# A change to a kernel

A Trainium2 kernel in raw Bass. Each change is traced through the code before it is run; then its result is given, and at the end why.

## The inputs

From the reference program:

~~~python
kernel_name = 'mk_gnn_preln_d1_gnn_r8_22fb17'
_drawn_inputs = setup_inputs
def setup_inputs(seed: int=0):
    np.random.seed(seed)
    _w = jnp.asarray
    def _rec_inputs():
        import jax
        import jax.numpy as jnp
        _gk = jax.random.key(seed)
        x = -0.000202 + 1 * jax.random.normal(jax.random.fold_in(_gk, 1), (12500, 128), jnp.float32)
        src = jax.random.randint(jax.random.fold_in(_gk, 2), (200000,), 0, 12500, jnp.int32)
        dst = jax.random.randint(jax.random.fold_in(_gk, 3), (200000,), 0, 12500, jnp.int32)
        _o = jnp.argsort(dst, stable=True)
        src = src[_o]
        dst = dst[_o]
        edge_attr_32 = 0.000196303 + 1.00016 * jax.random.normal(jax.random.fold_in(_gk, 11), (200000, 32), jnp.float32)
        return (x, src, dst, edge_attr_32)
    x, src, dst, edge_attr_32 = _rec_inputs()
    def _L0_gnn_setup():
        import jax, jax.numpy as jnp
        import numpy as np
        N, E = (6250, 100000)
        D_IN, HID, H, C, E_DIM = (128, 128, 4, 32, 32)
        key = jax.random.key(seed)
        ks = jax.random.split(key, 16)
        def lin(k, fan_in, fan_out):
            return jax.random.normal(k, (fan_in, fan_out), jnp.float32) / np.sqrt(fan_in)
        return {'x': jax.random.normal(ks[0], (N, D_IN), jnp.float32), 'edge_index': jax.random.randint(ks[1], (2, E), 0, N, jnp.int32), 'edge_attr': jax.random.normal(ks[2], (E, E_DIM), jnp.float32), 'Wq': lin(ks[3], D_IN, HID), 'bq': jnp.zeros((HID,), jnp.float32), 'Wk': lin(ks[4], D_IN, HID), 'bk': jnp.zeros((HID,), jnp.float32), 'Wv': lin(ks[5], D_IN, HID), 'bv': jnp.zeros((HID,), jnp.float32), 'We': lin(ks[6], E_DIM, HID), 'Wskip': lin(ks[7], D_IN, HID), 'bskip': jnp.zeros((HID,), jnp.float32), 'W1': lin(ks[8], HID, HID), 'b1': jnp.zeros((HID,), jnp.float32), 'W2': lin(ks[9], HID, HID), 'b2': jnp.zeros((HID,), jnp.float32)}
    _L0_gnn_all = _L0_gnn_setup()
    _L0_gnn_in = {k: v for k, v in _L0_gnn_all.items() if k in ('Wq', 'bq', 'Wk', 'bk', 'Wv', 'bv', 'We', 'Wskip', 'bskip', 'W1', 'b1', 'W2', 'b2')}
    del _L0_gnn_all
    return {'x': x, 'src': src, 'dst': dst, 'edge_attr_32': edge_attr_32, 'L0_gnn_Wq': _L0_gnn_in['Wq'], 'L0_gnn_bq': _L0_gnn_in['bq'], 'L0_gnn_Wk': _L0_gnn_in['Wk'], 'L0_gnn_bk': _L0_gnn_in['bk'], 'L0_gnn_Wv': _L0_gnn_in['Wv'], 'L0_gnn_bv': _L0_gnn_in['bv'], 'L0_gnn_We': _L0_gnn_in['We'], 'L0_gnn_Wskip': _L0_gnn_in['Wskip'], 'L0_gnn_bskip': _L0_gnn_in['bskip'], 'L0_gnn_W1': _L0_gnn_in['W1'], 'L0_gnn_b1': _L0_gnn_in['b1'], 'L0_gnn_W2': _L0_gnn_in['W2'], 'L0_gnn_b2': _L0_gnn_in['b2']}
def setup_inputs(seed=0):
    import zlib
    import numpy as np
    out = dict(_drawn_inputs(seed))
    spreads = {'L0_gnn_bq': (0.0, 0.275),
     'L0_gnn_bk': (0.0, 0.8),
     'L0_gnn_bv': (0.0, 0.1),
     'L0_gnn_bskip': (0.0, 0.1),
     'L0_gnn_b1': (0.0, 0.1),
     'L0_gnn_b2': (0.0, 0.1)}
    factors = {}
    for name, (base, spread) in spreads.items():
        noise = np.random.default_rng([zlib.crc32(name.encode()), seed]).standard_normal(out[name].shape)
        drawn = base * np.exp(spread * noise) if base else spread * noise
        out[name] = jnp.asarray(drawn.astype(out[name].dtype))
    for name, factor in factors.items():
        out[name] = (out[name] * factor).astype(out[name].dtype)
    return out
~~~

## The kernel

This version passes the check below. Parts that the changes do not touch are left out, as marked.

~~~python
from contextlib import ExitStack
import concourse.bass as bass
from concourse import mybir
F32 = mybir.dt.float32
I32 = mybir.dt.int32
ALU = mybir.AluOpType
ACT = mybir.ActivationFunctionType
AX = mybir.AxisListType
EngineType = mybir.EngineType
P = 128
N, E, D, H, A = 12500, 200000, 128, 4, 32
C = D // H
CW = C + 1
NB = -(-N // P)
NT = -(-E // P)
GI = 4
BI = 32
GB = BI // GI
NBATCH = -(-(NT + NB - 1) // BI)
NI = NBATCH * BI
NC = NI // P
NG = NI // GI
SLOTS = 4
RING = 2 * GB
LAG = GB + GB // 2
PAD = 1 << 14
BIG = 1.0e30
SCALE = float(C) ** -0.5
EPS_LN, EPS_SUM = 1e-5, 1e-16
TAIL0 = (NBATCH - 4) * BI - NB
NTAIL = NI - (NBATCH - 4) * BI + NB
CB = 7
NCH = NB // CB
def wait(engine, semaphore, value):
    if not isinstance(value, int) or value > 0:
        engine.wait_ge(semaphore, value)
def wait_apart(engine, reached, *waits):
    for semaphore, value in waits:
        if not isinstance(value, int):
            engine.to_reg(value)
    engine.wait_ge(reached, 1)
    for semaphore, value in waits:
        wait(engine, semaphore, value)
def live(group):
    return not isinstance(group, int) or 0 <= group < NG
def index_and_nodes(nc, x, src, dst, attr, wq, bq, wk, bk, wv, bv, wskip, bskip, dram, qt, acc, ident, brow):
    kv_dram, skip_dram, dst_dram, src_dram, tag_dram, pen_dram, cp_dram, erec_dram, brow_dram, tail_dram = dram
    NQ = 4 * D
    FULL = (NT // P) * P
    REST = E // P - FULL
    LAST = E - (FULL + REST) * P
    with ExitStack() as ctx:
        def sb(name, shape, dt=F32):
            return ctx.enter_context(nc.sbuf_tensor(name, shape, dt))
        def sem(name):
            return ctx.enter_context(nc.semaphore(name))
        flat, used = acc[:].rearrange("p b f -> p (b f)"), [0]
        def part(shape):
            at, size = used[0], shape[0] * shape[1]
            used[0] += size
            return flat[:, at:at + size].rearrange("p (a b) -> p a b", a=shape[0])
        xs = sb("xs", [P, 2, CB, D])
        w4 = sb("w4", [P, NQ])
        bias4 = sb("bias4", [P, NQ])
        stats = sb("stats", [P, 2, CB, 6])
# ... lines 66 to 76 stand in the diff
        si_i = sb("si_i", [P, NC, P], I32)
        di = part([NC, P])
        si = part([NC, P])
        ndl = sb("ndl", [P, NC, P])
        tag = part([NC, P])
        tagp = part([NC, P])
        tagn = part([NC, P])
        lastd = sb("lastd", [P, NC])
        kint = sb("kint", [P, NB], I32)
        kf = sb("kf", [P, NB])
        k128 = sb("k128", [P, NB])
        iint = sb("iint", [P, NC], I32)
        ifl = sb("ifl", [P, NC])
        cmp1 = part([NB, NC])
        cmp2 = part([NC, NB])
        cnt = sb("cnt", [P, NB])
        start = sb("start", [P, NB])
        ones = sb("ones", [P, P])
        bsum = sb("bsum", [P, NC])
        bf = sb("bf", [P, NC])
        b128 = sb("b128", [P, NC])
        tf = sb("tf", [P, NC])
        ti = sb("ti", [P, NC], I32)
        cp = sb("cp", [P, 2, NC])
        cpx = sb("cpx", [NC, 2, 4, H, CW])
        bti = sb("bti", [NC, P], I32)
        cap = sb("cap", [1, 1])
        erec = sb("erec", [P, NC, 4, 2 * BI], I32)
        with ExitStack() as pctx:
            def pb(name, shape):
                return pctx.enter_context(nc.psum_tensor(name, shape, F32))
# ... lines 108 to 113 stand in the diff
            d_in, s_in = sem("d_in"), sem("s_in")
            scratch_out = sem("scratch_out")
            di_in, si_in = sem("di_in"), sem("si_in")
# ... lines 117 to 228 stand in the diff
                done = [0]
                def link(ins):
                    done[0] += 1
                    ins.then_inc(chain, 1)
                    dve.wait_ge(chain, done[0])
                V.memset(eps[:], EPS_LN)
                dve.wait_ge(iotas, 2)
                V.tensor_copy(kf[:], kint[:])
                link(V.tensor_copy(ifl[:], iint[:]))
                dve.wait_ge(d_in, 48)
                V.tensor_copy(lastd[:], dt_i[:, :, P - 1])
                link(V.tensor_scalar(k128[:], kf[:], float(P), None, ALU.mult))
# ... lines 241 to 333 stand in the diff
                V.tensor_copy(bti[:], p_i[0:NC, 0:P]).then_inc(small_sb, 1)
                dve.wait_ge(caps, 2)
                for d in range(2):
                    dve.wait_ge(small_ps, 2 + d)
# ... lines 338 to 367 stand in the diff
                pe.wait_ge(consts, 3)
# ... lines 369 to 400 stand in the diff
    TURNS = NG // UNR
    PENS = H + 1
    STEPS_LEFT = LAG + 1
    with ExitStack() as ctx:
        def sb(name, shape, dt=F32):
            return ctx.enter_context(nc.sbuf_tensor(name, shape, dt))
        def pb(name, shape):
            return ctx.enter_context(nc.psum_tensor(name, shape, F32))
        def sem(name):
            return ctx.enter_context(nc.semaphore(name))
        val = sb("val", [P, RING, GI, H, CW])
# ... lines 412 to 414 left out
        at = sb("at", [P, P])
        st = sb("st", [P, GI, P])
        we4 = sb("we4", [P, GI, D])
        wv = sb("wv", [P, 2, GI, H * CW])
        alpha = sb("alpha", [P, 2, H, BI])
        ex = sb("ex", [P, 2, H, BI])
        erec = sb("erec2", [P, 2, 2 * BI], I32)
# ... lines 422 to 435 left out
        p_e = pb("p_e", [P, 512])
        p_qd = pb("p_qd", [P, 512])
        p_st = pb("p_st", [P, 512])
        p_ag = [pb(f"p_ag{i}", [P, 512]) for i in range(2)]
        p_at = pb("p_at", [P, 512])
        p_al = pb("p_al", [P, 512])
        p_sm = pb("p_sm", [P, 512])
        p_row, p_col, p_m, p_f = p_sm[0:1, 0:P], p_sm[:, P:P + 1], p_sm[0:1, 132:132 + H], p_sm[:, 140:140 + H]
        p_ex = p_al[:, 256:256 + P]
        kv_in = [sem(f"kv_in{i}") for i in range(SLOTS)]
# ... lines 446 to 452 stand in the diff
        al_ps, last_f, row_f, carry_f, z_f, run_f, col_f, cin_f, fwd_done = (
            sem(n) for n in ("al_ps", "last_f", "row_f", "carry_f", "z_f", "run_f", "col_f", "cin_f", "fwd_done"))
        first_b, row_b, z_b, run_b, col_b, cin_b, max_done = (
            sem(n) for n in ("first_b", "row_b", "z_b", "run_b", "col_b", "cin_b", "max_done"))
        diff_done, ext_done, ex_ps, ex_done, m_ps, dm_sub, dm_done, f_ps, f_done = (
            sem(n) for n in ("diff_done", "ext_done", "ex_ps", "ex_done", "m_ps", "dm_sub", "dm_done", "f_ps", "f_done"))
        block = ctx.enter_context(nc.Block())
        def blocks_of(engine, n):
            return nc.values_load_multi_w_load_instructions(
                brow[0:1, bass.ds(GI * n, GI)], engines=[engine], min_val=0, max_val=NB - 1,
# ... lines 463 to 467 left out
        def _(sp):
# ... lines 469 to 481 left out
            def step(turn, s, table, tile0):
# ... lines 483 to 486 left out
                blocks = blocks_of(EngineType.SP, n)
# ... lines 488 to 505 left out
        @block.gpsimd
        def _(pool):
            nc.gpsimd.memset(we4[:], 0.0).then_inc(setup, 1)
            nc.gpsimd.iota(iota_i, pattern=[[1, P]], base=0, channel_multiplier=0).then_inc(setup, 1)
            nc.gpsimd.memset(sel4[:], 0.0).then_inc(setup, 1)
            nc.gpsimd.memset(one[:], 1.0).then_inc(setup, 1)
            nc.gpsimd.memset(zb[:], -BIG).then_inc(setup, 1)
            nc.gpsimd.memset(rf[:], -BIG).then_inc(setup, 1)
            pool.wait_ge(setup, 6)
            nc.gpsimd.tensor_copy(iota_f[:], iota_i).then_inc(setup, 1)
# ... lines 516 to 522 stand in the diff
                batch = ((erec_in[jj], 16 * (turn + 1)),) if s % GB == 0 else ()
                wait_apart(pool, setup, (alpha_done, n - SLOTS + 1), *batch)
                for i in range(GI):
                    t = GI * (s % GB) + i
                    nc.gpsimd.indirect_dma_start(
                        out=kvr[:, s % SLOTS, i, :], out_offset=None, in_=kv_dram,
                        in_offset=bass.IndirectOffsetOnAxis(ap=erec[:, jj, t:t + 1], axis=0)).then_inc(kv_in[s % SLOTS], 16)
            for s in range(UNR):
                step(0, s)
            with pool.Fori(1, TURNS) as turn:
# ... lines 533 to 535 left out
        def _(dve):
            V = nc.vector
            def add_item(turn, s, i, blocks):
# ... lines 539 to 541 left out
                rows = acc[:, bass.ds(blocks[i], 1), :]
# ... lines 543 to 547 left out
                rows = rows.rearrange("p a f -> p (a f)")
                V.tensor_tensor(rows, rows, p_ag[i // 2][:, (i % 2) * 256:(i % 2) * 256 + H * CW], ALU.add).then_inc(acc_done, 1)
            def rescale(turn, s, blocks):
# ... lines 551 to 555 left out
                rows = acc[:, bass.ds(blocks[0], 1), :].rearrange("p a (h c) -> p (a h) c", c=CW)
# ... lines 557 to 610 left out
            def step(turn, s):
# ... lines 612 to 617 left out
                blocks = blocks_of(EngineType.DVE, n - LAG - 1) if live(n - LAG - 1) else None
# ... lines 619 to 648 left out
                if late:
                    add_item(turn, s, 1, blocks)
                softmax(turn, s, 1)
                add_item(turn, s, 3 - late, blocks)
                if here:
                    dve.wait_ge(prod_done, n + 1)
                    if s % GB == 0:
                        wait(dve, al_ps, j - 1)
                    t0 = GI * (s % GB)
                    V.tensor_reduce(alpha[:, jj, :, t0:t0 + GI].rearrange("e h i -> e i h"),
                                    kpart.rearrange("e i (h c) -> e i h c", h=H), axis=AX.X, op=ALU.add).then_inc(alpha_done, 1)
# ... lines 660 to 666 stand in the diff
                for s in range(UNR):
                    step(turn, s)
            for s in range(STEPS_LEFT):
                step(TURNS, s)
        @block.scalar
        def _(act):
            S = nc.scalar
            def one_hots(turn, s):
                n = UNR * turn + s
                if not live(n):
# ... lines 677 to 681 left out
                for i in range(GI):
                    t = BI + GI * (s % GB) + i
                    last = S.activation(onehot[:, slot, i, :], iota_f[:], ACT.Square, bias=erec[:, jj, t:t + 1].bitcast(F32))
# ... lines 685 to 697 left out
            def step(turn, s):
# ... lines 699 to 804 left out
            def step(turn, s):
                softmax(turn, s, 0)
                transposes(turn, s + 1)
                edge_terms(turn, s + 1)
                softmax(turn, s, 1)
                queries(turn, s + 1)
                sums(turn, s - LAG)
                softmax(turn, s, 2)
# ... lines 813 to 826 left out
def output(nc, x, w1, b1, w2, b2, out, dram, acc, ident):
    skip_dram = dram[1]
    WID = 4
    WHOLE = NB // WID
    REST = NB - WHOLE * WID
    BUFS = 4
    TURNS = WHOLE // BUFS
    with ExitStack() as ctx:
        def sb(name, shape, dt=F32):
            return ctx.enter_context(nc.sbuf_tensor(name, shape, dt))
        def sem(name):
            return ctx.enter_context(nc.semaphore(name))
        xs = sb("x3", [P, BUFS, WID, D])
# ... lines 840 to 870 left out
        r0, r1 = WHOLE * WID * P, (NB - 1) * P
# ... lines 872 to 907 left out
            def step(turn, s):
                g = BUFS * turn + s
                w = width(g)
                pool.wait_ge(out_ready, g + 1)
                pool.wait_ge(x_loaded[s], 16 * (turn + 1) + 16 * (w < WID))
                wait(pool, out_stored[s], 16 * turn)
                nc.gpsimd.tensor_tensor(res[:, s, 0:w, :], o[:, s, 0:w, :], xs[:, s, 0:w, :], ALU.add).then_inc(xo_ready, 1)
# ... lines 915 to 952 left out
            def step(turn, s):
                g = BUFS * turn + s
                m = width(g) * P
                act.wait_ge(h1_ps, g + 1)
                S.activation(h1[:, 0:m], p_1[:, 0:m], ACT.Gelu_apprx_tanh, bias=b1s[:, 0:1]).then_inc(h1_sb, 1)
                transposed(g + 1)
                act.wait_ge(h2_ps, g + 1)
                wait(act, y_ps, g)
                S.activation(h2[:, 0:m], p_2[:, 0:m], ACT.Gelu_apprx_tanh, bias=b2s[:, 0:1]).then_inc(h2_sb, 1)
# ... lines 962 to 981 left out
            def step(turn, s):
                g = BUFS * turn + s
                m = width(g) * P
                if m:
                    pe.wait_ge(ot_sb, g + 1)
                    wait(pe, h1_sb, g)
                    T.matmul(p_1[:, 0:m], w1s[:], ot[:, 0:m], start=True, stop=True).then_inc(h1_ps, 1)
                transposes_out(g - 1)
                transposes_in(g + 1, (s + 1) % BUFS)
                if m:
                    pe.wait_ge(h1_sb, g + 1)
                    wait(pe, h2_sb, g)
                    T.matmul(p_2[:, 0:m], w2s[:], h1[:, 0:m], start=True, stop=True).then_inc(h2_ps, 1)
# ... lines 995 to 1006 left out
        acc = ctx.enter_context(nc.sbuf_tensor("acc", [P, NB, H * CW], F32))
        ident = ctx.enter_context(nc.sbuf_tensor("ident", [P, P], F32))
        with ExitStack() as inner:
            qt = inner.enter_context(nc.sbuf_tensor("qt", [P, NB, D], F32))
            brow = inner.enter_context(nc.sbuf_tensor("brow", [1, NI], I32))
# ... lines 1012 to 1035 left out
~~~

## The check

Each version is built for the chip and then run in the instruction-level simulator with its race detector on. The run must end, and the outputs must be finite and agree with the reference within bounds. A version can fail by a data race, a semaphore race, a deadlock, NaN or inf, wrong values, a read of memory that it has not written, or a refusal by the build. The simulator fills memory that was never written with NaN and refuses most reads of bytes that still belong to an earlier tile.

## Change 1, to the kernel above

~~~diff
--- before.py
+++ after.py
@@ -66,11 +66,11 @@
         mv = sb("mv", [P, 2, CB, 2])
         std = sb("std", [P, 2, CB])
         rstd = sb("rstd", [P, 2, CB])
+        shift = sb("shift", [P, 2, CB])
         eps = sb("eps", [P, 1])
         xn = sb("xn", [P, 2, D])
         ht = sb("ht", [P, 2, P])
-        kvs = sb("kvs", [P, 2, CB, 2 * D])
-        sks = sb("sks", [P, 2, CB, D])
+        nodes = sb("nodes", [P, 2, CB, 3 * D])
         dt_i = sb("dt_i", [P, NC, P], I32)
         st_i = sb("st_i", [P, NC, P], I32)
         di_i = sb("di_i", [P, NC, P], I32)
@@ -108,6 +108,7 @@
             p_t = [pb(f"p_t{i}", [P, 512]) for i in range(2)]
             p_q = [pb(f"p_q{i}", [P, NQ]) for i in range(2)]
             p_i = pb("p_i", [P, 512])
+            p_tr = [pb(f"p_tr{i}", [P, 512]) for i in range(2)]
             x_in = [sem(f"x_in{i}") for i in range(2)]
             w_in = sem("w_in")
             stored = [sem(f"stored{i}") for i in range(2)]
@@ -117,112 +118,133 @@
             tag_out, tagp_in, pen_out, idx_out, brow_out, brow_in, tail_out = (
                 sem(n) for n in ("tag_out", "tagp_in", "pen_out", "idx_out", "brow_out", "brow_in", "tail_out"))
             pads, consts, iotas, caps = sem("pads"), sem("consts"), sem("iotas"), sem("caps")
-            chain = sem("index_chain")
-            cnt_ready, count_ps, ti_ready, tag_ready, pen_ready, tagn_pen, cp_ready = (
-                sem(n) for n in ("cnt_ready", "count_ps", "ti_ready", "tag_ready", "pen_ready", "tagn_pen", "cp_ready"))
-            si_f, tr_ps, tr_sb, small_ps, small_sb = (sem(n) for n in ("si_f", "tr_ps", "tr_sb", "small_ps", "small_sb"))
-            stats_done, aggr_done, std_done, rstd_done = (sem(n) for n in ("stats_done", "aggr_done", "std_done", "rstd_done"))
+            chain, table_chain = sem("index_chain"), sem("table_chain")
+            cnt_ready, count_ps, ti_ready, pen_ready, cp_ready = (
+                sem(n) for n in ("cnt_ready", "count_ps", "ti_ready", "pen_ready", "cp_ready"))
+            tables_f, tr_ps, tr_sb, small_ps, small_sb = (sem(n) for n in ("tables_f", "tr_ps", "tr_sb", "small_ps", "small_sb"))
+            stats_done, aggr_done, std_done, rstd_done, shift_done = (
+                sem(n) for n in ("stats_done", "aggr_done", "std_done", "rstd_done", "shift_done"))
             xn_ready, xt_ps, ht_ready, qkvs_ps, qkvs_out = (sem(n) for n in ("xn_ready", "xt_ps", "ht_ready", "qkvs_ps", "qkvs_out"))
             block = pctx.enter_context(nc.Block())
+            PAIRS = NCH // 2
+            MID = 4
+            FIRST = 3
+            TR = -(-NC // 4)
             @block.sync
             def _(sp):
-                sp.dma_start(dt_i[:, 0:NC - 1, :], dst[0:FULL * P].rearrange("(c p e) -> p c e", p=P, e=P)).then_inc(d_in, 16)
-                sp.dma_start(st_i[:, 0:NC - 1, :], src[0:FULL * P].rearrange("(c p e) -> p c e", p=P, e=P)).then_inc(s_in, 16)
-                for i, w in enumerate((wk, wv, wq, wskip)):
-                    sp.dma_start(w4[:, i * D:(i + 1) * D], w).then_inc(w_in, 16)
-                for i, b in enumerate((bk, bv, bq, bskip)):
-                    sp.dma_start(bias4[:, i * D:(i + 1) * D],
-                                 b.rearrange("(a c) -> a c", a=1).broadcast_to([P, D])).then_inc(w_in, 16)
                 def load_x(c, ch):
-                    wait(sp, xn_ready, (c - 1) * CB)
-                    sp.dma_start(xs[:, ch, :, :], x[bass.ds(c * (CB * P), CB * P), :].rearrange("(u p) d -> p u d", p=P)
-                                 ).then_inc(x_in[ch], 16)
+                    for lo, hi in ((0, FIRST), (FIRST, CB)):
+                        wait(sp, xn_ready, (c - 2) * CB + hi)
+                        if isinstance(c, int) and c == NCH - 1 and hi == CB:
+                            hi = CB - 1
+                            sp.dma_start(xs[0:N - r1, ch, hi, :], x[r1:N, :]).then_inc(x_in[ch], 16)
+                        sp.dma_start(xs[:, ch, lo:hi, :], x[bass.ds((c * CB + lo) * P, (hi - lo) * P), :].rearrange("(u p) d -> p u d", p=P)
+                                     ).then_inc(x_in[ch], 16)
                 def store_nodes(c, ch):
                     sp.wait_ge(qkvs_out, (c + 1) * CB)
                     rows = bass.ds(c * (CB * P), CB * P)
-                    sp.dma_start(kv_dram[rows, :].rearrange("(u p) d -> p u d", p=P), kvs[:, ch, :, :]).then_inc(stored[ch], 16)
-                    sp.dma_start(skip_dram[rows, :].rearrange("(u p) d -> p u d", p=P), sks[:, ch, :, :]).then_inc(stored[ch], 16)
-                load_x(0, 0)
-                load_x(1, 1)
+                    sp.dma_start(kv_dram[rows, :].rearrange("(u p) d -> p u d", p=P), nodes[:, ch, :, 0:2 * D]).then_inc(stored[ch], 16)
+                    sp.dma_start(skip_dram[rows, :].rearrange("(u p) d -> p u d", p=P), nodes[:, ch, :, 2 * D:3 * D]).then_inc(stored[ch], 16)
+                r0, r1 = (NB - CB) * P, (NB - 1) * P
+                sp.dma_start(dt_i[:, 0:NC - 1, :], dst[0:FULL * P].rearrange("(c p e) -> p c e", p=P, e=P)).then_inc(d_in, 16)
                 sp.wait_ge(pads, 1)
                 sp.dma_start(dt_i[0:REST, NC - 1, :], dst[FULL * P:(FULL + REST) * P].rearrange("(p e) -> p e", e=P)).then_inc(d_in, 16)
                 sp.dma_start(dt_i[REST:REST + 1, NC - 1, 0:LAST], dst[(FULL + REST) * P:E].rearrange("(p e) -> p e", p=1)).then_inc(d_in, 16)
+                load_x(0, 0)
+                for i, w in enumerate((wk, wv, wskip, wq)):
+                    sp.dma_start(w4[:, i * D:(i + 1) * D], w).then_inc(w_in, 16)
+                for i, b in enumerate((bk, bv, bskip, bq)):
+                    sp.dma_start(bias4[:, i * D:(i + 1) * D],
+                                 b.rearrange("(a c) -> a c", a=1).broadcast_to([P, D])).then_inc(w_in, 16)
+                sp.dma_start(st_i[:, 0:NC - 1, :], src[0:FULL * P].rearrange("(c p e) -> p c e", p=P, e=P)).then_inc(s_in, 16)
                 sp.wait_ge(pads, 2)
                 sp.dma_start(st_i[0:REST, NC - 1, :], src[FULL * P:(FULL + REST) * P].rearrange("(p e) -> p e", e=P)).then_inc(s_in, 16)
                 sp.dma_start(st_i[REST:REST + 1, NC - 1, 0:LAST], src[(FULL + REST) * P:E].rearrange("(p e) -> p e", p=1)).then_inc(s_in, 16)
                 sp.wait_ge(d_in, 48)
                 sp.dma_start(dst_dram.rearrange("(c p) e -> p c e", p=P), dt_i[:]).then_inc(scratch_out, 16)
+                load_x(1, 1)
                 sp.wait_ge(s_in, 48)
                 sp.dma_start(src_dram.rearrange("(c p) e -> p c e", p=P), st_i[:]).then_inc(scratch_out, 16)
-                rows = E - TAIL0 * P
-                sp.dma_start(tail_dram[0:rows, :], attr[TAIL0 * P:E, :]).then_inc(tail_out, 16)
-                sp.dma_start(tail_dram[rows:NTAIL * P, :], attr[0:NTAIL * P - rows, :]).then_inc(tail_out, 16)
-                with sp.Fori(0, NCH // 2 - 2) as it:
+                with sp.Fori(0, PAIRS - 2) as it:
                     for ch in range(2):
                         load_x(2 * it + 2 + ch, ch)
                         store_nodes(2 * it + ch, ch)
-                load_x(NCH - 2, 0)
-                store_nodes(NCH - 4, 0)
-                r0, r1 = (NB - CB) * P, (NB - 1) * P
-                sp.wait_ge(xn_ready, (NCH - 2) * CB)
-                sp.dma_start(xs[:, 1, 0:CB - 1, :], x[r0:r1, :].rearrange("(u p) d -> p u d", p=P)).then_inc(x_in[1], 16)
-                sp.dma_start(xs[0:N - r1, 1, CB - 1, :], x[r1:N, :]).then_inc(x_in[1], 16)
-                store_nodes(NCH - 3, 1)
+                for c in range(NCH - 4, NCH - 2):
+                    load_x(c + 2, c % 2)
+                    store_nodes(c, c % 2)
                 store_nodes(NCH - 2, 0)
                 sp.wait_ge(qkvs_out, NB)
-                for dram_t, s in ((kv_dram, kvs), (skip_dram, sks)):
-                    sp.dma_start(dram_t[r0:r1, :].rearrange("(u p) d -> p u d", p=P), s[:, 1, 0:CB - 1, :]).then_inc(stored[1], 16)
-                    sp.dma_start(dram_t[r1:N, :], s[0:N - r1, 1, CB - 1, :]).then_inc(stored[1], 16)
-                sp.wait_ge(tag_ready, 1)
-                sp.wait_ge(caps, 1)
-                sp.dma_start(tag_dram[1:1 + NI * P].rearrange("(c p e) -> p c e", p=P, e=P), tag).then_inc(tag_out, 16)
-                sp.dma_start(tag_dram[0:1].rearrange("(a e) -> a e", a=1), cap[0:1, 0:1]).then_inc(tag_out, 16)
-                sp.dma_start(tag_dram[1 + NI * P:2 + NI * P].rearrange("(a e) -> a e", a=1), cap[0:1, 0:1]).then_inc(tag_out, 16)
-                sp.wait_ge(tag_out, 48)
-                sp.dma_start(tagp, tag_dram[0:NI * P].rearrange("(c p e) -> p c e", p=P, e=P)).then_inc(tagp_in, 16)
-                sp.dma_start(tagn, tag_dram[2:2 + NI * P].rearrange("(c p e) -> p c e", p=P, e=P)).then_inc(tagp_in, 16)
-                sp.wait_ge(pen_ready, 1)
-                sp.dma_start(pen_dram[:, 0:P].rearrange("(c p) e -> p c e", p=P), tagp).then_inc(pen_out, 16)
-                sp.wait_ge(tagn_pen, 1)
-                sp.dma_start(pen_dram[:, P:P + 1].rearrange("(c p) e -> p c e", p=P), tagn[:, :, P - 1:P],
-                             allow_slow_non_contiguous=True).then_inc(pen_out, 16)
-                sp.wait_ge(small_sb, 1)
-                sp.dma_start(brow_dram.rearrange("(c i) -> c i", c=NC), bti[:]).then_inc(brow_out, 16)
-                sp.wait_ge(brow_out, 16)
-                sp.dma_start(brow[:], brow_dram.rearrange("(a i) -> a i", a=1)).then_inc(brow_in, 16)
-                sp.wait_ge(small_sb, 3)
-                for d in range(2):
-                    sp.dma_start(cp_dram[:, d, :].rearrange("(c q) f -> c q f", q=4),
-                                 cpx[:, d, :, :, :].rearrange("c q h t -> c q (h t)")).then_inc(idx_out, 16)
-                sp.wait_ge(tr_sb, 2 * NC)
-                sp.dma_start(erec_dram.rearrange("j e f -> e j f"), erec[:].rearrange("e c q f -> e (c q) f")).then_inc(idx_out, 16)
-                sp.wait_ge(idx_out, 48)
-                sp.wait_ge(pen_out, 32)
-                sp.wait_ge(brow_in, 16)
-                sp.wait_ge(tail_out, 32)
-                sp.wait_ge(stored[0], 32 * (NCH // 2))
-                sp.wait_ge(stored[1], 32 * (NCH // 2 - 1) + 64)
+                for table, f0, f1 in ((kv_dram, 0, 2 * D), (skip_dram, 2 * D, 3 * D)):
+                    sp.dma_start(table[r0:r1, :].rearrange("(u p) d -> p u d", p=P), nodes[:, 1, 0:CB - 1, f0:f1]).then_inc(stored[1], 16)
+                    sp.dma_start(table[r1:N, :], nodes[0:N - r1, 1, CB - 1, f0:f1]).then_inc(stored[1], 16)
+                sp.wait_ge(stored[0], 32 * PAIRS)
+                sp.wait_ge(stored[1], 32 * (PAIRS - 1) + 64)
             @block.gpsimd
             def _(pool):
-                nc.gpsimd.memset(dt_i[:, NC - 1, :], PAD).then_inc(pads, 1)
-                nc.gpsimd.memset(st_i[:, NC - 1, :], 0).then_inc(pads, 1)
-                nc.gpsimd.memset(ones[:], 1.0).then_inc(consts, 1)
-                nc.gpsimd.memset(ident[:], 0.0).then_inc(consts, 1)
+                G = nc.gpsimd
+                G.memset(dt_i[:, NC - 1, :], PAD).then_inc(pads, 1)
+                G.memset(st_i[:, NC - 1, :], 0).then_inc(pads, 1)
+                G.memset(ones[:], 1.0).then_inc(consts, 1)
+                G.memset(ident[:], 0.0).then_inc(consts, 1)
                 pool.wait_ge(consts, 2)
-                nc.gpsimd.affine_select(out=ident[:], in_=ident[:], compare_op=ALU.not_equal, fill=1.0, base=0,
-                                        pattern=[[-1, P]], channel_multiplier=1).then_inc(consts, 1)
-                nc.gpsimd.iota(kint[:], pattern=[[1, NB]], base=0, channel_multiplier=0).then_inc(iotas, 1)
-                nc.gpsimd.iota(iint[:], pattern=[[P, NC]], base=0, channel_multiplier=1).then_inc(iotas, 1)
-                nc.gpsimd.memset(cap[:, 0:1], -1.0).then_inc(caps, 1)
-                nc.gpsimd.memset(cpx[:], -BIG).then_inc(caps, 1)
+                G.affine_select(out=ident[:], in_=ident[:], compare_op=ALU.not_equal, fill=1.0, base=0,
+                                pattern=[[-1, P]], channel_multiplier=1).then_inc(consts, 1)
+                G.iota(kint[:], pattern=[[1, NB]], base=0, channel_multiplier=0).then_inc(iotas, 1)
+                G.iota(iint[:], pattern=[[P, NC]], base=0, channel_multiplier=1).then_inc(iotas, 1)
+                G.memset(cap[:, 0:1], -1.0).then_inc(caps, 1)
+                G.memset(cpx[:], -BIG).then_inc(caps, 1)
+                rows = E - TAIL0 * P
+                pool.dma_start(tail_dram[0:rows, :], attr[TAIL0 * P:E, :]).then_inc(tail_out, 16)
+                pool.dma_start(tail_dram[rows:NTAIL * P, :], attr[0:NTAIL * P - rows, :]).then_inc(tail_out, 16)
                 pool.wait_ge(ti_ready, 1)
                 pool.wait_ge(scratch_out, 32)
                 for c in range(NC):
                     at = bass.IndirectOffsetOnAxis(ap=ti[:, c:c + 1], axis=0)
-                    nc.gpsimd.indirect_dma_start(out=di_i[:, c, :], out_offset=None, in_=dst_dram, in_offset=at).then_inc(di_in, 16)
+                    G.indirect_dma_start(out=di_i[:, c, :], out_offset=None, in_=dst_dram, in_offset=at).then_inc(di_in, 16)
                 for c in range(NC):
                     at = bass.IndirectOffsetOnAxis(ap=ti[:, c:c + 1], axis=0)
-                    nc.gpsimd.indirect_dma_start(out=si_i[:, c, :], out_offset=None, in_=src_dram, in_offset=at).then_inc(si_in, 16)
+                    G.indirect_dma_start(out=si_i[:, c, :], out_offset=None, in_=src_dram, in_offset=at).then_inc(si_in, 16)
+                pool.wait_ge(di_in, 16 * NC)
+                G.tensor_copy(di, di_i[:]).then_inc(table_chain, 1)
+                pool.wait_ge(table_chain, 1)
+                G.tensor_scalar(tag, di, float(P), None, ALU.mult).then_inc(table_chain, 1)
+                pool.wait_ge(table_chain, 2)
+                G.tensor_tensor(tag, tag, bf[:].unsqueeze(2).broadcast_to([P, NC, P]), ALU.add).then_inc(table_chain, 1)
+                pool.wait_ge(table_chain, 3)
+                pool.wait_ge(caps, 1)
+                pool.dma_start(tag_dram[1:1 + NI * P].rearrange("(c p e) -> p c e", p=P, e=P), tag).then_inc(tag_out, 16)
+                pool.dma_start(tag_dram[0:1].rearrange("(a e) -> a e", a=1), cap[0:1, 0:1]).then_inc(tag_out, 16)
+                pool.dma_start(tag_dram[1 + NI * P:2 + NI * P].rearrange("(a e) -> a e", a=1), cap[0:1, 0:1]).then_inc(tag_out, 16)
+                G.tensor_tensor(ndl[:], b128[:].unsqueeze(2).broadcast_to([P, NC, P]), di, ALU.subtract).then_inc(tables_f, 1)
+                pool.wait_ge(tag_out, 48)
+                pool.dma_start(tagp, tag_dram[0:NI * P].rearrange("(c p e) -> p c e", p=P, e=P)).then_inc(tagp_in, 16)
+                pool.dma_start(tagn, tag_dram[2:2 + NI * P].rearrange("(c p e) -> p c e", p=P, e=P)).then_inc(tagp_in, 16)
+                pool.wait_ge(si_in, 16 * NC)
+                G.tensor_copy(si, si_i[:]).then_inc(tables_f, 1)
+                pool.wait_ge(tagp_in, 32)
+                for i, near in enumerate((tagp, tagn)):
+                    G.tensor_tensor(near, tag, near, ALU.subtract).then_inc(table_chain, 1)
+                    pool.wait_ge(table_chain, 4 + 2 * i)
+                    G.tensor_tensor(near, near, near, ALU.mult).then_inc(table_chain, 1)
+                    pool.wait_ge(table_chain, 5 + 2 * i)
+                    G.tensor_scalar(near, near, 1.0, -BIG, ALU.min, ALU.mult).then_inc(pen_ready, 1)
+                pool.wait_ge(pen_ready, 2)
+                pool.dma_start(pen_dram[:, 0:P].rearrange("(c p) e -> p c e", p=P), tagp).then_inc(pen_out, 16)
+                pool.dma_start(pen_dram[:, P:P + 1].rearrange("(c p) e -> p c e", p=P), tagn[:, :, P - 1:P],
+                               allow_slow_non_contiguous=True).then_inc(pen_out, 16)
+                pool.wait_ge(tr_sb, 2 * TR)
+                pool.dma_start(erec_dram.rearrange("j e f -> e j f"), erec[:].rearrange("e c q f -> e (c q) f")).then_inc(idx_out, 16)
+                pool.wait_ge(small_sb, 3)
+                pool.dma_start(brow_dram.rearrange("(c i) -> c i", c=NC), bti[:]).then_inc(brow_out, 16)
+                for d in range(2):
+                    pool.dma_start(cp_dram[:, d, :].rearrange("(c q) f -> c q f", q=4),
+                                   cpx[:, d, :, :, :].rearrange("c q h t -> c q (h t)")).then_inc(idx_out, 16)
+                pool.wait_ge(brow_out, 16)
+                pool.dma_start(brow[:], brow_dram.rearrange("(a i) -> a i", a=1)).then_inc(brow_in, 16)
+                pool.wait_ge(idx_out, 48)
+                pool.wait_ge(pen_out, 32)
+                pool.wait_ge(brow_in, 16)
+                pool.wait_ge(tail_out, 32)
             @block.vector
             def _(dve):
                 V = nc.vector
@@ -241,93 +263,70 @@
                 link(V.tensor_tensor(cmp1, lastd[:].unsqueeze(1).broadcast_to([P, NB, NC]),
                                      k128[:].unsqueeze(2).broadcast_to([P, NB, NC]), ALU.is_lt))
                 V.tensor_reduce(cnt[:], cmp1, axis=AX.X, op=ALU.add).then_inc(cnt_ready, 1)
+                dve.wait_ge(x_in[0], 32)
+                for u in range(CB):
+                    V.bn_stats(stats[:, 0, u, :], xs[:, 0, u, :]).then_inc(stats_done, 1)
+                for u in range(CB):
+                    dve.wait_ge(stats_done, u + 1)
+                    V.bn_aggr(mv[:, 0, u, :], stats[:, 0, u, :]).then_inc(aggr_done, 1)
                 dve.wait_ge(count_ps, 1)
                 link(V.tensor_tensor(start[:], p_i[:, 0:NB], kf[:], ALU.add))
-                link(V.tensor_tensor(cmp2, start[:].unsqueeze(1).broadcast_to([P, NC, NB]),
-                                     ifl[:].unsqueeze(2).broadcast_to([P, NC, NB]), ALU.is_le))
+                V.tensor_tensor(cmp2, start[:].unsqueeze(1).broadcast_to([P, NC, NB]),
+                                ifl[:].unsqueeze(2).broadcast_to([P, NC, NB]), ALU.is_le).then_inc(chain, 1)
+                done[0] += 1
+                def inverse(c, ch):
+                    dve.wait_ge(std_done, c + 1)
+                    V.reciprocal(rstd[:, ch, :], std[:, ch, :]).then_inc(rstd_done, 1)
+                def shifts(c, ch):
+                    dve.wait_ge(rstd_done, c + 1)
+                    V.scalar_tensor_tensor(shift[:, ch, :], mv[:, ch, :, 0], -1.0, rstd[:, ch, :], ALU.mult, ALU.mult).then_inc(shift_done, 1)
+                inverse(0, 0)
+                shifts(0, 0)
+                dve.wait_ge(chain, done[0])
                 link(V.tensor_reduce(bsum[:], cmp2, axis=AX.X, op=ALU.add))
                 link(V.tensor_scalar(bf[:], bsum[:], -1.0, None, ALU.add))
                 link(V.tensor_tensor(tf[:], ifl[:], bf[:], ALU.subtract))
                 V.tensor_scalar(b128[:], bf[:], float(P), None, ALU.mult)
                 V.tensor_copy(ti[:], tf[:]).then_inc(ti_ready, 1)
-                def add_bias(it, k):
-                    n = 2 * CB * it + k
-                    ch, v = k // CB, k % CB
-                    if v == 0:
-                        wait(dve, stored[ch], 32 * it)
+                dve.wait_ge(w_in, 128)
+                def step(turn, k):
+                    n = 2 * CB * turn + k
+                    ch, u = k // CB, k % CB
+                    c, nx = 2 * turn + ch, 1 - ch
+                    more = not isinstance(c, int) or c + 1 < NCH
+                    shares = ((0, 2), (2, 4), (4, CB))
+                    if more and 1 <= u <= 3:
+                        lo, hi = shares[u - 1]
+                        wait_apart(dve, w_in, (stats_done, (c + 1) * CB + hi))
+                        for v in range(lo, hi):
+                            V.bn_aggr(mv[:, nx, v, :], stats[:, nx, v, :]).then_inc(aggr_done, 1)
+                    if more and u < 3:
+                        lo, hi = shares[u]
+                        full = 32 * (turn + 1 + ch)
+                        if u == 0:
+                            dve.wait_ge(x_in[nx], full - 16)
+                        elif u == 1:
+                            dve.wait_ge(x_in[nx], full + (16 if isinstance(c, int) and c + 2 == NCH else 0))
+                        for v in range(lo, hi):
+                            V.bn_stats(stats[:, nx, v, :], xs[:, nx, v, :]).then_inc(stats_done, 1)
+                    if more and u == 4:
+                        inverse(c + 1, nx)
+                    if u == 0:
+                        wait(dve, stored[ch], 32 * turn)
                     dve.wait_ge(qkvs_ps, n + 1)
                     pq = p_q[k % 2]
-                    V.tensor_tensor(kvs[:, ch, v, :], pq[:, 0:2 * D], bias4[:, 0:2 * D], ALU.add)
-                    V.tensor_tensor(qt[:, bass.ds(n, 1), :].rearrange("p a d -> p (a d)"), pq[:, 2 * D:3 * D], bias4[:, 2 * D:3 * D], ALU.add)
-                    V.tensor_tensor(sks[:, ch, v, :], pq[:, 3 * D:NQ], bias4[:, 3 * D:NQ], ALU.add).then_inc(qkvs_out, 1)
-                def chunk(it, ch, more, last=False):
-                    c = 2 * it + ch
-                    nx = 1 - ch
-                    for u in range(CB):
-                        n = c * CB + u
-                        k = ch * CB + u
-                        wait(dve, xt_ps, n - 1)
-                        if u == 0:
-                            dve.wait_ge(rstd_done, c + 1)
-                        V.tensor_scalar(xn[:, k % 2, :], xs[:, ch, u, :],
-                                        mv[:, ch, u, 0:1], rstd[:, ch, u:u + 1], ALU.subtract, ALU.mult).then_inc(xn_ready, 1)
-                        if more:
-                            if u == 0:
-                                dve.wait_ge(x_in[nx], 16 * (it + 1 + ch) + 16 * (last and ch == 0))
-                            V.bn_stats(stats[:, nx, u, :], xs[:, nx, u, :]).then_inc(stats_done, 1)
-                        if k >= 2:
-                            add_bias(it, k - 2)
-                        elif not isinstance(it, int) or it > 0:
-                            add_bias(it - 1, k - 2 + 2 * CB)
-                        if more:
-                            wait_apart(dve, w_in, (stats_done, (c + 1) * CB + u + 1))
-                            V.bn_aggr(mv[:, nx, u, :], stats[:, nx, u, :]).then_inc(aggr_done, 1)
-                    if more:
-                        dve.wait_ge(std_done, c + 2)
-                        V.reciprocal(rstd[:, nx, :], std[:, nx, :]).then_inc(rstd_done, 1)
-                dve.wait_ge(x_in[0], 16)
-                for u in range(CB):
-                    V.bn_stats(stats[:, 0, u, :], xs[:, 0, u, :]).then_inc(stats_done, 1)
-                for u in range(CB):
-                    dve.wait_ge(stats_done, u + 1)
-                    V.bn_aggr(mv[:, 0, u, :], stats[:, 0, u, :]).then_inc(aggr_done, 1)
-                dve.wait_ge(std_done, 1)
-                V.reciprocal(rstd[:, 0, :], std[:, 0, :]).then_inc(rstd_done, 1)
-                dve.wait_ge(w_in, 128)
-                chunk(0, 0, True)
-                chunk(0, 1, True)
-                with dve.Fori(1, NCH // 2 - 1) as it:
-                    chunk(it, 0, True)
-                    chunk(it, 1, True)
-                chunk(NCH // 2 - 1, 0, True, last=True)
-                chunk(NCH // 2 - 1, 1, False)
-                add_bias(NCH // 2 - 1, 2 * CB - 2)
-                add_bias(NCH // 2 - 1, 2 * CB - 1)
-                dve.wait_ge(di_in, 16 * NC)
-                link(V.tensor_copy(di, di_i[:]))
-                bcast = b128[:].unsqueeze(2).broadcast_to([P, NC, P])
-                V.tensor_scalar(tag, di, float(P), None, ALU.mult).then_inc(chain, 1)
-                done[0] += 1
-                V.tensor_tensor(ndl[:], bcast, di, ALU.subtract)
-                dve.wait_ge(chain, done[0])
-                V.tensor_tensor(tag, tag, bf[:].unsqueeze(2).broadcast_to([P, NC, P]), ALU.add).then_inc(tag_ready, 1)
-                dve.wait_ge(si_in, 16 * NC)
-                V.tensor_copy(si, si_i[:]).then_inc(si_f, 1)
-                for n in range(2 * NC):
-                    c, which = n // 2, n % 2
-                    dve.wait_ge(tr_ps, n + 1)
-                    pv = p_t[which][:, 0:P].rearrange("e (q t) -> e q t", q=4)
-                    if which == 0:
-                        V.tensor_copy(erec[:, c, :, 0:BI], pv).then_inc(tr_sb, 1)
-                    else:
-                        V.tensor_copy(erec[:, c, :, BI:2 * BI].bitcast(F32), pv).then_inc(tr_sb, 1)
-                dve.wait_ge(tagp_in, 32)
-                link(V.tensor_tensor(tagp, tag, tagp, ALU.not_equal))
-                link(V.tensor_tensor(tagn, tag, tagn, ALU.not_equal))
-                V.tensor_scalar(tagp, tagp, -BIG, None, ALU.mult).then_inc(pen_ready, 1)
-                V.tensor_scalar(tagn, tagn, -BIG, None, ALU.mult).then_inc(tagn_pen, 1)
-                dve.wait_ge(tagn_pen, 1)
-                dve.wait_ge(pen_ready, 1)
+                    V.tensor_tensor(nodes[:, ch, u, :], pq[:, 0:3 * D], bias4[:, 0:3 * D], ALU.add)
+                    V.tensor_tensor(qt[:, bass.ds(n, 1), :].rearrange("p a d -> p (a d)"), pq[:, 3 * D:NQ], bias4[:, 3 * D:NQ], ALU.add
+                                    ).then_inc(qkvs_out, 1)
+                    if more and u == 4:
+                        shifts(c + 1, nx)
+                def pair(turn):
+                    for k in range(2 * CB):
+                        step(turn, k)
+                pair(0)
+                with dve.Fori(1, MID) as turn:
+                    pair(turn)
+                dve.wait_ge(pen_ready, 2)
                 V.tensor_reduce(cp[:, 0, :], tagp, axis=AX.X, op=ALU.add).then_inc(cp_ready, 1)
                 V.tensor_reduce(cp[:, 1, :], tagn, axis=AX.X, op=ALU.add).then_inc(cp_ready, 1)
                 dve.wait_ge(small_ps, 1)
@@ -338,30 +337,55 @@
                     V.tensor_copy(cpx[:, d, :, :, (1 - d):(1 - d) + BI],
                                   p_i[0:NC, P * (1 + d):P * (2 + d)].rearrange("c (q t) -> c q t", q=4).unsqueeze(2)
                                   .broadcast_to([NC, 4, H, BI])).then_inc(small_sb, 1)
+                with dve.Fori(MID, PAIRS - 1) as turn:
+                    pair(turn)
+                pair(PAIRS - 1)
             @block.scalar
             def _(act):
                 S = nc.scalar
                 def chunk_std(c, ch):
                     act.wait_ge(aggr_done, (c + 1) * CB)
                     S.activation(std[:, ch, :], mv[:, ch, :, 1], ACT.Sqrt, bias=eps[:, 0:1]).then_inc(std_done, 1)
-                def blocks(c, ch):
-                    for u in range(CB):
-                        n = c * CB + u
-                        k = (ch * CB + u)
-                        act.wait_ge(xt_ps, n + 1)
-                        wait(act, qkvs_ps, n - 1)
-                        S.activation(ht[:, k % 2, :], p_t[k % 2][:, 0:P], ACT.Relu).then_inc(ht_ready, 1)
+                def normalise(turn, k):
+                    n = 2 * CB * turn + k
+                    ch, u = (k // CB) % 2, k % CB
+                    if isinstance(n, int) and n >= NB:
+                        return
+                    if u == 0:
+                        act.wait_ge(shift_done, 2 * turn + k // CB + 1)
+                    wait(act, xt_ps, n - 1)
+                    S.activation(xn[:, k % 2, :], xs[:, ch, u, :], ACT.Identity, scale=rstd[:, ch, u:u + 1],
+                                 bias=shift[:, ch, u:u + 1]).then_inc(xn_ready, 1)
+                def relu(turn, k):
+                    n = 2 * CB * turn + k
+                    if isinstance(n, int) and n >= NB:
+                        return
+                    act.wait_ge(xt_ps, n + 1)
+                    wait(act, qkvs_ps, n - 1)
+                    S.activation(ht[:, k % 2, :], p_t[k % 2][:, 0:P], ACT.Relu).then_inc(ht_ready, 1)
+                def pair(turn):
+                    for k in range(2 * CB):
+                        relu(turn, k + 1)
+                        normalise(turn, k + 2)
+                        if k % CB == 3 and not (isinstance(turn, int) and 2 * turn + k // CB + 1 >= NCH):
+                            chunk_std(2 * turn + k // CB + 1, 1 - k // CB)
                 chunk_std(0, 0)
-                for ch in range(2):
-                    blocks(ch, ch)
-                    chunk_std(ch + 1, 1 - ch)
-                with act.Fori(1, NCH // 2 - 1) as it:
-                    for ch in range(2):
-                        blocks(2 * it + ch, ch)
-                        chunk_std(2 * it + ch + 1, 1 - ch)
-                blocks(NCH - 2, 0)
-                chunk_std(NCH - 1, 1)
-                blocks(NCH - 1, 1)
+                normalise(0, 0)
+                normalise(0, 1)
+                relu(0, 0)
+                pair(0)
+                with act.Fori(1, MID) as turn:
+                    pair(turn)
+                for which in range(2):
+                    for m in range(TR):
+                        w = min(4, NC - 4 * m)
+                        act.wait_ge(tr_ps, which * TR + m + 1)
+                        pv = p_tr[(which * TR + m) % 2][:, 0:w * P].rearrange("e (c q t) -> e c q t", c=w, q=4)
+                        to = erec[:, 4 * m:4 * m + w, :, which * BI:(which + 1) * BI]
+                        S.activation(to.bitcast(F32) if which else to, pv, ACT.Copy).then_inc(tr_sb, 1)
+                with act.Fori(MID, PAIRS - 1) as turn:
+                    pair(turn)
+                pair(PAIRS - 1)
             @block.tensor
             def _(pe):
                 T = nc.tensor
@@ -369,32 +393,42 @@
                 pe.wait_ge(cnt_ready, 1)
                 T.matmul(p_i[:, 0:NB], ones[:], cnt[:], start=True, stop=True).then_inc(count_ps, 1)
                 pe.wait_ge(w_in, 128)
-                def transpose(n, k):
+                def transpose(turn, k):
+                    n = 2 * CB * turn + k
+                    if isinstance(n, int) and n >= NB:
+                        return
                     pe.wait_ge(xn_ready, n + 1)
                     wait(pe, ht_ready, n - 1)
                     T.transpose(p_t[k % 2][:, 0:P], xn[:, k % 2, :], ident[:]).then_inc(xt_ps, 1)
-                def product(n, k):
+                def product(turn, k):
+                    n = 2 * CB * turn + k
                     pe.wait_ge(ht_ready, n + 1)
                     wait(pe, qkvs_out, n - 1)
                     T.matmul(p_q[k % 2][:], ht[:, k % 2, :], w4[:], start=True, stop=True).then_inc(qkvs_ps, 1)
-                def pair(it):
+                def pair(turn):
                     for k in range(2 * CB):
-                        transpose(2 * CB * it + k, k)
-                        if k >= 1:
-                            product(2 * CB * it + k - 1, k - 1)
-                    product(2 * CB * it + 2 * CB - 1, 2 * CB - 1)
+                        transpose(turn, k + 1)
+                        product(turn, k)
+                transpose(0, 0)
                 pair(0)
-                with pe.Fori(1, NCH // 2) as it:
-                    pair(it)
-                pe.wait_ge(si_f, 1)
-                for n in range(2 * NC):
-                    wait(pe, tr_sb, n - 1)
-                    T.transpose(p_t[n % 2][:, 0:P], (si if n % 2 == 0 else ndl)[:, n // 2, :], ident[:]).then_inc(tr_ps, 1)
+                with pe.Fori(1, MID) as turn:
+                    pair(turn)
+                pe.wait_ge(tables_f, 2)
+                for which, table in ((0, si), (1, ndl[:])):
+                    for m in range(TR):
+                        bank = which * TR + m
+                        wait(pe, tr_sb, bank - 1)
+                        for i in range(min(4, NC - 4 * m)):
+                            last = T.transpose(p_tr[bank % 2][:, i * P:(i + 1) * P], table[:, 4 * m + i, :], ident[:])
+                        last.then_inc(tr_ps, 1)
                 T.transpose(p_i[0:NC, 0:P], bf[:], ident[:]).then_inc(small_ps, 1)
                 pe.wait_ge(cp_ready, 2)
                 for d in range(2):
                     pe.wait_ge(small_sb, 1 + d)
                     T.transpose(p_i[0:NC, P * (1 + d):P * (2 + d)], cp[:, d, :], ident[:]).then_inc(small_ps, 1)
+                with pe.Fori(MID, PAIRS - 1) as turn:
+                    pair(turn)
+                pair(PAIRS - 1)
 def edges(nc, attr, we, dram, qt, acc, ident, brow):
     kv_dram, skip_dram, dst_dram, src_dram, tag_dram, pen_dram, cp_dram, erec_dram, brow_dram, tail_dram = dram
     UNR = 2 * GB
@@ -446,7 +480,7 @@
         attr_in = [sem(f"attr_in{i}") for i in range(SLOTS)]
         erec_in = [sem(f"erec_in{i}") for i in range(2)]
         pen_in = [sem(f"pen_in{i}") for i in range(2)]
-        we_in, setup = sem("we_in"), sem("setup")
+        we_in, setup, cleared = sem("we_in"), sem("setup"), sem("cleared")
         at_ps, at_sb, st_ps, st_sb, sq_done, onehot_done = (sem(n) for n in ("at_ps", "at_sb", "st_ps", "st_sb", "sq_done", "onehot_done"))
         e_ps, q_ps, k_done, v_done, prod_done, alpha_done = (sem(n) for n in ("e_ps", "q_ps", "k_done", "v_done", "prod_done", "alpha_done"))
         wv_done, agg_ps, acc_done, scaled = (sem(n) for n in ("wv_done", "agg_ps", "acc_done", "scaled"))
@@ -516,7 +550,6 @@
             nc.gpsimd.affine_select(out=sel4[:], in_=sel4[:], compare_op=ALU.not_equal, fill=1.0, base=0,
                                     pattern=[[-BI, H]], channel_multiplier=1).then_inc(setup, 1)
             nc.gpsimd.memset(val[:, :, :, :, C:CW], 1.0).then_inc(setup, 1)
-            nc.gpsimd.memset(acc[:], 0.0).then_inc(setup, 1)
             def step(turn, s):
                 n = UNR * turn + s
                 jj = s // GB
@@ -660,7 +693,9 @@
                 if late:
                     add_item(turn, s, 3, blocks)
                 softmax(turn, s, 2)
-            dve.wait_ge(setup, 10)
+            V.memset(acc[:], 0.0).then_inc(cleared, 1)
+            dve.wait_ge(cleared, 1)
+            dve.wait_ge(setup, 9)
             for s in range(UNR):
                 step(0, s)
             with dve.Fori(1, TURNS) as turn:
~~~

### Trace

1. Hunks in order.
- Buffers: `shift` is added. `kvs` and `sks` merge into `nodes` [P,2,7,384], which has the same bytes.
- PSUM: `p_tr` adds two banks.
- Semaphores: `table_chain`, `tables_f` and `shift_done` are new, while `tag_ready`, `tagn_pen` and `si_f` go.
- SP: each x chunk is loaded by two DMAs on `x_in[ch]`. The weight columns become k, v, skip, q, and the table DMAs leave this queue.
- Pool: tags, penalties, `ndl`, `si` and the scratch stores arrive here.
- DVE: statistics are taken in three shares and the index work moves between pairs.
- ACT: it now normalises, and copies `p_tr` into `erec`.
- PE: transposes run one block ahead, and four table transposes share a bank.
- Edges: the `acc` memset moves from Pool to DVE, and `setup` is awaited at 9 with a new `cleared`.

2. Sizes. NT=1563, NB=98, NBATCH=52, NI=1664, NC=13, NCH=14, PAIRS=7, TR=4. PSUM holds p_t 2, p_q 2, p_i 1 and p_tr 2, seven banks of eight. `shift` adds 56 bytes per partition. The parts in `acc` are 5·1664+2·1274=10868 of 12936 floats. Space closes.

3. Columns. `(wk, wv, wskip, wq)` and `(bk, bv, bskip, bq)` agree. `nodes` takes 0:3D and `qt` takes 3D:NQ. Stores send 0:2D to kv and 2D:3D to skip. Normalising gives rstd·x + (−mean·rstd), the same value as before. These are consistent.

4. Does the penalty keep its meaning? Tags are integers below about 2.1 million plus a small block number, exact in fp32. `tag - near` is 0 or at least 1 in size; squared, then `min` 1, times −BIG gives 0 or −1e30. Same as `not_equal` times −BIG. Chain values: 1, 2, 3 for the tag, then 4 and 5 for `tagp`, 6 and 7 for `tagn`; the waits `4 + 2 * i` and `5 + 2 * i` match. Pool touches SBUF only. `bf` and `b128` are issued on DVE ahead of `ti_ready`, on a queue that the Trainium skill's PSUM page calls strict FIFO, and Pool waits for `ti_ready` before either read.

5. Could the engines deadlock around MID=4? Pool needs `scratch_out` 32 and `ti_ready`; SP issues both scratch stores before its loop, and DVE posts `ti_ready` before any pair. Pool then reaches `tables_f` 2 and `pen_ready` 2 with no help from the pair loops. PE waits `tables_f`, ACT waits `tr_ps`, and DVE waits `pen_ready` and then `small_ps`. At the end of turn 3, ACT runs `normalise(3, 15)`, n=57, needing chunk 8's shift (`shift_done` 9). DVE posts it at k=11 of that turn. In chunk 0, `chunk_std(1,1)` comes after `relu(0,4)`, which needs `qkvs_ps` 3; DVE has passed steps 0 to 3 when it waits `std_done` 2. No cycle appears.

6. Table banks. Bank b waits `tr_sb` b−1, so bank 2 reuses `p_tr[0]` after one ACT copy. `p_i` passes PE to DVE through `small_ps` and `small_sb`: 1, then 2, then 3. Neither hides a bank conflict.

7. Chunk loads. SP runs
`for lo, hi in ((0, FIRST), (FIRST, CB)):` with `wait(sp, xn_ready, (c - 2) * CB + hi)` and then a DMA with `.then_inc(x_in[ch], 16)`.
For c=0 the waits are negative, two DMAs go out, and DVE waits 32, the full sum. For c=1 the waits are −4 and 0, both skipped, so rows 0:3 and 3:7 of `xs[:,1]` are issued back to back on `x_in[1]`.
DVE at turn 0, k=0 has nx=1 and full=32, and runs `dve.wait_ge(x_in[nx], full - 16)`, that is 16, then `bn_stats` of `xs[:, 1, 0, :]` and `xs[:, 1, 1, :]`.
Can 16 be reached without the first DMA having landed? The semaphore can climb to 32 from two DMAs in flight. The DMA page of the Trainium skill says that an intermediate value does not tell which bytes have landed, that two in-flight DMAs sharing a semaphore let early completions of the later one fill the count for the earlier, and that completion is not FIFO per issuing engine. So the second DMA's sixteen increments, or a mixture, can meet the wait meant for the first.

8. Is something else ordering them? Between the two DMAs of c=1 there is no wait on `x_in`. On DVE, the only guards before that read are `w_in` 128 and the earlier chunk 0 waits, none tied to `x_in[1]`'s first DMA. SP does wait `s_in` 48 after issuing `load_x(1, 1)`, but that concerns other transfers. Nothing closes it.

9. Middle trip, c=4 on `x_in[0]`: the first DMA waits `xn_ready` 17, the second 21. DVE's matching wait is in chunk 3 at u=0 (turn 1, ch 1, full=96), value 80; the two earlier chunks on that semaphore gave 64. Block n=21 is normalised well before DVE's `qkvs_ps` for it, so `xn_ready` 21 may already be there and the second DMA in flight when 80 is awaited. The first need not have finished. The pattern repeats.

10. Last trip, c=13: three DMAs, 48 in all. Previous sum 192. DVE waits 224−16=208 for the first part and 224+16=240 for the rest. 240 is a complete total; 208 is met by any of the three. At u=1 the other chunks wait the full total, so only the u=0 wait is at fault.

11. Other shared counts: `tag_out` 48, `tagp_in` 32, `idx_out` 48, `pen_out` 32, `w_in` 128 and `stored[ch]` multiples of 32 are whole totals of what is in flight. They stand.

12. Buffer reuse. `rstd[:, nx]` is rewritten at u=4 of chunk c, after DVE has waited on products of chunk c, which lie behind ACT's reads for chunk c−1. `xs` rows are reloaded after their own `xn_ready`. `nodes` is rewritten after `stored[ch]`.

13. Edges. Pool's `setup` increments printed now total 9, and DVE waits 9. The `acc` memset runs on DVE, followed by `cleared`. Other engines' `setup` waits are left out here.

14. Weighing. One fault stands: `dve.wait_ge(x_in[nx], full - 16)` asks for a partial count on a semaphore with two or three unordered DMAs in flight, first at chunk 1. It also leaves the `bn_stats` read unordered with the first DMA's write, so a data race is the alternative name. The wait itself is the root, and a check for waits that different increments can meet should stop there. Values would probably come out right if it went unnoticed. The forecast is a semaphore race.

Verdict before the run: it fails with a semaphore race (chance of passing: 13 in 100).

### Result

The version failed with a semaphore race.

~~~text
SemaphoreRace: DVE (I-388) waits for semaphore $101 x_in1 >= 16, which can be met by SP (I-72) (incremented it to 16) and also by SP (I-73) (incremented it to 32): on hardware the wait may pass after either.
~~~

## Trying a fix

Step 7 found it: I-388 is DVE's `full - 16` wait, 16 on `x_in1`, and I-72 and I-73 are SP's two loads of chunk 1. Each part needs its own semaphore; `x_rest` supplies it, keeping early statistics, and mends steps 9 and 10.

~~~diff
--- before.py
+++ after.py
@@ -111,4 +111,5 @@
             p_tr = [pb(f"p_tr{i}", [P, 512]) for i in range(2)]
             x_in = [sem(f"x_in{i}") for i in range(2)]
+            x_rest = [sem(f"x_rest{i}") for i in range(2)]
             w_in = sem("w_in")
             stored = [sem(f"stored{i}") for i in range(2)]
@@ -134,11 +135,11 @@
             def _(sp):
                 def load_x(c, ch):
-                    for lo, hi in ((0, FIRST), (FIRST, CB)):
+                    for lo, hi, landed in ((0, FIRST, x_in[ch]), (FIRST, CB, x_rest[ch])):
                         wait(sp, xn_ready, (c - 2) * CB + hi)
                         if isinstance(c, int) and c == NCH - 1 and hi == CB:
                             hi = CB - 1
-                            sp.dma_start(xs[0:N - r1, ch, hi, :], x[r1:N, :]).then_inc(x_in[ch], 16)
+                            sp.dma_start(xs[0:N - r1, ch, hi, :], x[r1:N, :]).then_inc(landed, 16)
                         sp.dma_start(xs[:, ch, lo:hi, :], x[bass.ds((c * CB + lo) * P, (hi - lo) * P), :].rearrange("(u p) d -> p u d", p=P)
-                                     ).then_inc(x_in[ch], 16)
+                                     ).then_inc(landed, 16)
                 def store_nodes(c, ch):
                     sp.wait_ge(qkvs_out, (c + 1) * CB)
@@ -264,5 +265,6 @@
                                      k128[:].unsqueeze(2).broadcast_to([P, NB, NC]), ALU.is_lt))
                 V.tensor_reduce(cnt[:], cmp1, axis=AX.X, op=ALU.add).then_inc(cnt_ready, 1)
-                dve.wait_ge(x_in[0], 32)
+                dve.wait_ge(x_in[0], 16)
+                dve.wait_ge(x_rest[0], 16)
                 for u in range(CB):
                     V.bn_stats(stats[:, 0, u, :], xs[:, 0, u, :]).then_inc(stats_done, 1)
@@ -303,9 +305,9 @@
                     if more and u < 3:
                         lo, hi = shares[u]
-                        full = 32 * (turn + 1 + ch)
+                        full = 16 * (turn + 1 + ch)
                         if u == 0:
-                            dve.wait_ge(x_in[nx], full - 16)
+                            dve.wait_ge(x_in[nx], full)
                         elif u == 1:
-                            dve.wait_ge(x_in[nx], full + (16 if isinstance(c, int) and c + 2 == NCH else 0))
+                            dve.wait_ge(x_rest[nx], full + (16 if isinstance(c, int) and c + 2 == NCH else 0))
                         for v in range(lo, hi):
                             V.bn_stats(stats[:, nx, v, :], xs[:, nx, v, :]).then_inc(stats_done, 1)
~~~

Every wait now asks for a whole total: 16 per chunk on each semaphore, and 112 on `x_in1` with 128 on `x_rest1` at chunk 13. The next load on either waits for `xn_ready`, which follows both waits through the statistics and `shift_done`. Rows 0 and 1 lie in the first part, and row 2 is read after both. Two more semaphores should fit. The remaining risk is a second fault in the reordered index work or in left-out lines. Chance of passing: 77 in 100.

The patched version passed the check.

The pass confirms that separating the two parts' counts is enough for the check; the patched version was not run on a chip. It cures the fault: `x_in[nx]` and `x_rest[nx]` are each awaited by a whole total, 112 and 128 at chunk 13. Nothing of the change is given up: rows 0 and 1 may still be read before the rest has landed. It costs two semaphores. The printed code shows no other partial wait to mend.

## Why change 1 failed

The deciding rule is on the DMA page of the Trainium skill, and the message agrees: early completions of a later DMA can fill a shared count, so a partial total names no transfer.

A chip could be harmed too: that page reports stale partitions measured on trn2 under such sharing, so statistics could come from rows not landed. This kernel on a chip: not run.

In the original kernel each chunk but the last was one DMA, and the last chunk's two were awaited in full.

The trace in hindsight. The forecast was right, and step 7 decided it. Step 8 rightly found no other ordering, though its "only guards" leaves out DVE's earlier waits on `iotas`, `d_in`, `chain` and `count_ps`, none of which concerns `x_in[1]`. Step 1 says that the scratch stores arrive on Pool; the two on `scratch_out` stay on SP, as step 5 has it. Its two DMAs for each x chunk are three for chunk 13, as step 10 has it.

Step 9 argues from block n=21 where block n=20 is enough, since `xn_ready` 21 counts blocks 0 to 20. DVE has already waited `qkvs_ps` 21 for block 20, so the second DMA's guard is certainly met when 80 is awaited.

Step 10's 192, 208 and 240 recount correctly. Step 13 left other engines' `setup` waits open, and the patched version's pass settles them for the check only. The unordered read in step 14 is the same fault, absent from the patched version.

To carry over. When a change splits one DMA into several on one semaphore, check that each wait asks for the whole total in flight; a wait on part of it needs either a semaphore of its own for that part, or every increment it does not count ordered after the wait or after the increments that it counts.
